# A change to a kernel

A Trainium2 kernel in raw Bass. Each change is traced through the code before it is run; then its result is given, and at the end why.

## The inputs

From the reference program:

~~~python
kernel_name = 'mk_macaron_d2_jaxref_r8_ac9f55'
~~~

The reference program's inputs, by name, type and shape:

~~~text
L0_attn_x: float32 [8, 256, 128]
L0_attn_W_f: float32 [384, 128]
L0_attn_b_f: float32 [384]
L0_attn_W_down: float32 [128, 192]
L0_ffn_W_router: float32 [8, 128]
L0_ffn_W_gate: float32 [8, 512, 128]
L0_ffn_W_up: float32 [8, 512, 128]
L0_ffn_W_down: float32 [8, 128, 512]
L1_attn_Wq: float32 [128, 128]
L1_attn_bq: float32 [128]
L1_attn_Wk: float32 [128, 128]
L1_attn_bk: float32 [128]
L1_attn_Wv: float32 [128, 128]
L1_attn_bv: float32 [128]
L1_attn_Wo: float32 [128, 128]
L1_attn_bo: float32 [128]
L1_ffn_Wg: float32 [16, 128]
L1_ffn_W1: float32 [16, 128, 128]
L1_ffn_b1: float32 [16, 128]
L1_ffn_W2: float32 [16, 128, 128]
L1_ffn_b2: float32 [16, 128]
L1_ffn_W3: float32 [16, 128, 128]
L1_ffn_b3: float32 [16, 128]
~~~

## The kernel

This version passes the check below. Parts that the changes do not touch are left out, as marked.

~~~python
from contextlib import ExitStack
import numpy as np
import concourse.bass as bass
import concourse.mybir as mybir
P = 128
TOK = 2048
SEQ = 256
CH = 4
CT = TOK // CH
TI = CT // P
NB = CT // SEQ
D = 128
E0, F0, FB = 8, 512, 4
E1 = 16
GR = 4
H, HD = 16, 8
HG = 4
EH = 192
MROW = 28
SCALE = 1.0 / float(np.sqrt(np.float32(HD)))
EPS = 1e-5
S0N, S1N = E0 * FB, E1
LAG = 4
C_ID, C_IOTA, C_TRI, C_MLQ, C_MLK, C_POW, C_EPS = 0, 128, 144, 160, 161, 162, 166
C_MASK1, C_MASK2, C_END = 170, 298, 426
JOBS = [("F1", c) for c in range(CH)] + [("F2", c) for c in range(CH)] \
     + [("G1", c) for c in range(CH)] + [("G2", c) for c in range(CH)]
def job_of(stage, c):
    return JOBS.index((stage, c))
def first_step(j):
    return S0N * min(j, 8) + S1N * max(j - 8, 0)
def steps(j):
    return S0N if j < 8 else S1N
def norm_pieces(stage, c):
    return [(n, stage, c) for n in ("ln_stats", "ln_rstd", "ln_scale", "ln_transpose", "ln_hi", "ln_lo")]
def weigh_pieces(stage, c):
    names = ["route_logits"]
    names += ["f_top", "f_gap", "f_places", "f_gates"] if stage[0] == "F" else \
        ["g_exp", "g_sigmoid", "g_groups", "g_choose", "g_top", "g_places", "g_weights"]
    return [(n, stage, c) for n in names + ["route_transpose", "route_out"]]
def route_pieces(stage, c):
    return norm_pieces(stage, c) + weigh_pieces(stage, c)
def attention_pieces(c):
    units = NB * HG
    out = []
    for i in range(2 * HG):
        out += [("att_qk", c, i)] + ([("att_qk_hi", c, i - 1), ("att_qk_split", c, i - 1)] if i else [])
    out += [("att_v", c, 0), ("att_qk_hi", c, 2 * HG - 1), ("att_qk_split", c, 2 * HG - 1), ("att_v_out", c, 0)]
    out += [("att_keys", c, 0)]
    for p in range(3):
        out += [("att_max", c, 0, p), ("att_max_out", c, 0, p)]
    out += [("att_keys", c, 1), ("att_shift", c, 0), ("att_shift_out", c, 0)]
    tail = []
    for u in range(units):
        more = u + 1 < units
        body = [("att_exp", c, u, 0)]
        for p in range(3):
            body += [("att_max", c, u + 1, p)] * more + [("att_exp_out", c, u, p)]
            body += [("att_exp", c, u, p + 1)] * (p < 2) + [("att_max_out", c, u + 1, p)] * more
        body += [("att_keys", c, u + 2)] * (u + 2 < units)
        body += [("att_shift", c, u + 1), ("att_shift_out", c, u + 1)] * more
        if tail:
            mixed = []
            for k, piece in enumerate(body):
                mixed.append(piece)
                mixed += tail[k * len(tail) // len(body):(k + 1) * len(tail) // len(body)]
            body, tail = mixed, []
        out += body + [("att_pv", c, u), ("att_pv_out", c, u)]
        if (u + 1) % HG == 0:
            b = u // HG
            if b + 1 < NB:
                out += [("att_v", c, b + 1), ("att_v_out", c, b + 1)]
            for t in range(SEQ // P):
                tail += [(n, c, b, t) for n in ("att_gather", "att_norm", "att_turn", "att_turn_out", "att_out", "att_add")]
    return out + tail
def side_pieces(j):
    out = []
    if j < 3:
        out += route_pieces("F1", j + 1)
    if j == 0:
        return out
    stage, c = JOBS[j - 1]
    out += [("post_transpose", j - 1, 0), ("post_add", j - 1, 0)]
    if stage == "F1":
        out += norm_pieces("A", c)
        for k in range(2):
            out += [(n, c, k) for n in ("rec_project", "rec_gates", "rec_input", "rec_scan")]
        out += [("rec_down", c, 0), ("rec_add", c, 0)]
        out += route_pieces("F2", c)
    elif stage == "F2":
        out += route_pieces("G1", c)
    elif stage == "G1":
        out += norm_pieces("B", c) + attention_pieces(c) + route_pieces("G2", c)
    return out
NORMS = [("F1", 0)] + [(p[1], p[2]) for j in range(len(JOBS)) for p in side_pieces(j) if p[0] == "ln_stats"]
ROUTES = [x for x in NORMS if x[0] in ("F1", "F2", "G1", "G2")]
def build(nc, x_d, const_d, wf_d, wg_d, ws_d, wa_d, wfd_d, wo_d, bf_d, b13_d, b2_d, aug_d, bv_d, bo_d, out_d):
    f32, f32r, bf16, u32 = mybir.dt.float32, mybir.dt.float32r, mybir.dt.bfloat16, mybir.dt.uint32
    ALU, ACT, AX = mybir.AluOpType, mybir.ActivationFunctionType, mybir.AxisListType
    ctx = ExitStack()
    with ctx:
        def sb(name, shape, dt=f32):
            return ctx.enter_context(nc.sbuf_tensor(name, shape, dt))
        def ps(name):
            return ctx.enter_context(nc.psum_tensor(name, [P, 512], f32))
        def sem(name):
            return ctx.enter_context(nc.semaphore(name))
        x = sb("x", [P, CH * TI, D])
        w_hi = sb("w_hi", [P, E0, 3 * F0], f32r)
        w_lo = sb("w_lo", [P, E0, 3 * F0], f32r)
        ws_hi = sb("ws_hi", [P, 536], f32r)
        ws_lo = sb("ws_lo", [P, 536], f32r)
        arena = sb("arena", [P, 2, 1536])
# ... lines 114 to 136 left out
        bf_half = sb("bf_half", [P, 4])
# ... lines 138 to 164 left out
        den = sb("den", [P, TI])
        rec = arena[:, :, :].rearrange("p a n -> p (a n)")
        r_a, r_z, r_g = (rec[:, i * CT:(i + 1) * CT] for i in range(3))
        r_h = [rec[:, (3 + k) * CT:(4 + k) * CT] for k in range(2)]
        prob = rec[:, 0:3 * CT]
        o_pad = rec[:, 3 * CT:5 * CT].rearrange("p (g t) -> p g t", g=HG)
        wh = w_hi[:, 4:8, :].rearrange("p a n -> p (a n)")
        wl = w_lo[:, 4:8, :].rearrange("p a n -> p (a n)")
# ... lines 173 to 179 left out
        w_scr = nc.dram_tensor("w_scr", (len(JOBS), E1, CT), f32, kind="Internal").ap()
        pg = [ps(f"pg{i}") for i in range(2)]
        pu = [ps(f"pu{i}") for i in range(2)]
        pacc = ps("pacc")
        pa, pb, pc = ps("pa"), ps("pb"), ps("pc")
        consts_in, smalls_in, x_in = sem("consts_in"), sem("smalls_in"), [sem(f"x_in{i}") for i in range(CH)]
        staged = [sem(f"staged{i}") for i in range(2)]
        w_split = sem("w_split")
        ws_split = sem("ws_split")
        setup_dve = sem("setup_dve")
        dve_chain, pool_chain = sem("dve_chain"), sem("pool_chain")
        gate_mm, up_mm, down_mm = sem("gate_mm"), sem("up_mm"), sem("down_mm")
        silu_done, weighted, hid_done, hi_done, lo_done = (
            sem(n) for n in ("silu_done", "weighted", "hid_done", "hi_done", "lo_done"))
        wbc_in = [sem(f"wbc_in{i}") for i in range(4)]
        wTm_in, b2_mm = sem("wTm_in"), sem("b2_mm")
        y_out, y_turned, x_added = sem("y_out"), sem("y_turned"), sem("x_added")
        ln_mv, ln_rs, ln_nrm, ln_T, ln_hi, ln_lo = (
            sem(n) for n in ("ln_mv", "ln_rs", "ln_nrm", "ln_T", "ln_hi", "ln_lo"))
        lg_mm, lg_read, lg_act, act_exp, w_tm, wT_mm, wT_out, w_stored = (
            sem(n) for n in ("lg_mm", "lg_read", "lg_act", "act_exp", "w_tm", "wT_mm", "wT_out", "w_stored"))
        rec_mm, rec_sig, rec_h, rec_y, rec_x = (sem(n) for n in ("rec_mm", "rec_sig", "rec_h", "rec_y", "rec_x"))
        qk_mm, qk_rd, qk_res = sem("qk_mm"), sem("qk_rd"), sem("qk_res")
        v_mm, v_out = sem("v_mm"), sem("v_out")
        k_zero, k_apart = sem("k_zero"), sem("k_apart")
        s1_mm, s1_max, m_T, q_shift, s2_mm, s2_exp, pv_mm, pv_out = (
            sem(n) for n in ("s1_mm", "s1_max", "m_T", "q_shift", "s2_mm", "s2_exp", "pv_mm", "pv_out"))
        o_T, o_nrm, o_T2, o_T2out, att_y, att_x = (
            sem(n) for n in ("o_T", "o_nrm", "o_T2", "o_T2out", "att_y", "att_x"))
        stored = sem("stored")
        block = ctx.enter_context(nc.Block())
        smalls = [(wfd[:, :, :], wfd_d), (wo[:, :], wo_d), (bf[:, :], bf_d), (b13[:, :, :], b13_d), (b2[:, :], b2_d),
                  (bv[:, :], bv_d.to_broadcast([P, D])), (bo[:, :], bo_d)]
        def nth_norm(stage, c):
            return NORMS.index((stage, c)) + 1
        def nth_route(stage, c):
            return ROUTES.index((stage, c)) + 1
        def norm_target(stage, c):
            if stage in ("A", "B"):
                return a_hi[:, :], a_lo[:, :]
            return n_hi[:, c * CT:(c + 1) * CT], n_lo[:, c * CT:(c + 1) * CT]
        def x_ready(eng, stage, c):
            if stage == "F1":
                eng.wait_ge(x_in[c], 16)
            elif stage == "F2":
                eng.wait_ge(rec_x, c + 1)
            elif stage == "G2":
                eng.wait_ge(att_x, 4 * (c + 1))
            else:
                eng.wait_ge(x_added, {"A": 0, "G1": 4, "B": 8}[stage] + c + 1)
        def place(j):
            pieces = side_pieces(j)
            skip = 3 * (LAG + 1) if j else 0
            at = {}
            for k, piece in enumerate(pieces):
                at.setdefault(skip + k * (3 * steps(j) - skip) // len(pieces), []).append(piece)
            return at
        placed = [place(j) for j in range(len(JOBS))]
        def pieces_at(j, i, subs):
            return [piece for s in subs for piece in placed[j].get(3 * i + s, [])]
        @block.tensor
        def _(pe):
            def mm3(out, lh, ll, rh, rl, start=True, stop=True):
                nc.tensor.matmul(out, lh, rh, start=start, stop=False)
                nc.tensor.matmul(out, lh, rl, start=False, stop=False)
                return nc.tensor.matmul(out, ll, rh, start=False, stop=stop)
            reader = {"pa": None, "pb": None, "pc": None}
            def take(bank):
                if reader[bank] is not None:
                    pe.wait_ge(*reader[bank])
            def ln_transpose(stage, c):
                n = nth_norm(stage, c)
                pe.wait_ge(ln_nrm, n)
                take("pa")
                for t in range(TI):
                    last = nc.tensor.transpose(pa[:, t * P:(t + 1) * P], nrm[:, t, :], ident)
                last.then_inc(ln_T, 1)
                reader["pa"] = (ln_lo, n)
            def route_logits(stage, c):
                n = nth_norm(stage, c)
                e, off = (E0, 512) if stage[0] == "F" else (E1, 520)
                pe.wait_ge(ln_hi, n)
                pe.wait_ge(ln_lo, n)
                take("pb")
                for t in range(TI):
                    s = slice(c * CT + t * P, c * CT + (t + 1) * P)
                    last = mm3(pb[:, t * e:(t + 1) * e], n_hi[:, s], n_lo[:, s], ws_hi[:, off:off + e], ws_lo[:, off:off + e])
                last.then_inc(lg_mm, 1)
                reader["pb"] = (lg_read, nth_route(stage, c))
            def route_transpose(stage, c):
                n = nth_route(stage, c)
                e = E0 if stage[0] == "F" else E1
                pe.wait_ge(w_tm, n)
                take("pb")
                for t in range(TI):
                    last = nc.tensor.transpose(pb[0:e, t * P:(t + 1) * P], wtm[:, t, 0:e], ident)
                last.then_inc(wT_mm, 1)
                reader["pb"] = (wT_out, n)
            def post_transpose(j, _):
                pe.wait_ge(y_out, j + 1)
                take("pc")
                for t in range(TI):
                    last = nc.tensor.transpose(pc[:, t * P:(t + 1) * P], y_fm[:, t * P:(t + 1) * P], ident)
                last.then_inc(y_turned, 1)
                reader["pc"] = (x_added, j + 1)
            def rec_project(c, k):
                pe.wait_ge(ln_hi, nth_norm("A", c))
                pe.wait_ge(ln_lo, nth_norm("A", c))
                for i, (name, bank) in enumerate((("pa", pa), ("pb", pb))):
                    take(name)
                    o = (2 * k + i) * P
                    last = mm3(bank[:, :], ws_hi[:, o:o + P], ws_lo[:, o:o + P], a_hi[:, :], a_lo[:, :])
                    reader[name] = (rec_sig, 3 * (2 * c + k) + 2) if i == 0 else (rec_h, 2 * c + k + 1)
                last.then_inc(rec_mm, 1)
            def rec_down(c, _):
                pe.wait_ge(rec_h, 2 * (c + 1))
                take("pc")
                for t in range(TI):
                    s = slice(t * P, (t + 1) * P)
                    nc.tensor.matmul(pc[:, s], r_h[0][:, s], wfd[:, 0, :], start=True, stop=False)
                    last = nc.tensor.matmul(pc[:, s], r_h[1][0:EH - P, s], wfd[0:EH - P, 1, :], start=False, stop=True)
                last.then_inc(rec_y, 1)
                reader["pc"] = (rec_x, c + 1)
            def att_qk(c, i):
                if i == 0:
                    pe.wait_ge(ln_hi, nth_norm("B", c))
                    pe.wait_ge(ln_lo, nth_norm("B", c))
                    pe.wait_ge(w_split, E0 + 6)
                g, what = i // 2, i % 2
                name, bank = (("pa", pa), ("pb", pb))[what]
                take(name)
                o = (what * HG + g) * P
                mm3(bank[:, :], wa_hi[:, o:o + P], wa_lo[:, o:o + P], a_hi[:, :], a_lo[:, :], stop=False)
                nc.tensor.matmul(bank[:, :], aug_hi[:, o:o + P], pos_r, start=False, stop=False)
                nc.tensor.matmul(bank[:, :], aug_lo[:, o:o + P], pos_r, start=False, stop=True).then_inc(qk_mm, 1)
                reader[name] = (qk_res, 8 * c + i + 1)
            def att_v(c, b):
                take("pc")
                for t in range(SEQ // P):
                    s = slice(b * SEQ + t * P, b * SEQ + (t + 1) * P)
                    last = mm3(pc[:, t * P:(t + 1) * P], a_hi[:, s], a_lo[:, s], wa_hi[:, 1024:1152], wa_lo[:, 1024:1152])
                last.then_inc(v_mm, 1)
                reader["pc"] = (v_out, 2 * c + b + 1)
            def att_max(c, u, p):
                b, g = divmod(u, HG)
                nth = 3 * (8 * c + u) + p
                name, bank = "pa", pa
                if p == 0:
                    pe.wait_ge(k_apart, 2 * (8 * c + u + 1))
                take(name)
                heads = range(4) if p == 0 else range(2 * p - 2, 2 * p)
                w = P if p == 0 else SEQ
                for i, h in enumerate(heads):
                    t0 = b * SEQ + (0 if p == 0 else P)
                    nc.tensor.matmul(bank[:, i * w:(i + 1) * w], q_r[:, g, t0:t0 + P],
                                     k_one[:, u % 2, h, 0:w], start=True, stop=False)
                    last = nc.tensor.matmul(bank[:, (i + 1) * w - P:(i + 1) * w], ident_b[:, :], mask1_b[:, :],
                                            start=False, stop=True)
                last.then_inc(s1_mm, 1)
                reader[name] = (s1_max, nth + 1)
            def att_shift(c, u):
                pe.wait_ge(s1_max, 3 * (8 * c + u + 1))
                take("pb")
                for t in range(SEQ // P):
                    last = nc.tensor.transpose(pb[:, t * P:(t + 1) * P], mpad[:, t, :], ident)
                last.then_inc(m_T, 1)
                reader["pb"] = (q_shift, 8 * c + u + 1)
            def att_exp(c, u, p):
                b, g = divmod(u, HG)
                nth = 3 * (8 * c + u) + p
                name, bank = "pb", pb
                if p == 0:
                    pe.wait_ge(q_shift, 8 * c + u + 1)
                take(name)
                heads = range(4) if p == 2 else range(2 * p, 2 * p + 2)
                w = P if p == 2 else SEQ
                for i, h in enumerate(heads):
                    s0 = P if p == 2 else 0
                    nc.tensor.matmul(bank[:, i * w:(i + 1) * w], k_one[:, u % 2, h, s0:s0 + P],
                                     qs_r[:, u % 2, SEQ - w:SEQ], start=True, stop=False)
                    last = nc.tensor.matmul(bank[:, i * w:i * w + P], ident_b[:, :], mask2_b[:, :],
                                            start=False, stop=True)
                last.then_inc(s2_mm, 1)
                reader[name] = (s2_exp, nth + 1)
            def att_pv(c, u):
                b, g = divmod(u, HG)
                pe.wait_ge(s2_exp, 3 * (8 * c + u + 1))
                if g == 0:
                    pe.wait_ge(v_out, 2 * c + b + 1)
                take("pc")
                for h in range(4):
# ... lines 371 to 376 left out
                reader["pc"] = (pv_out, 8 * c + u + 1)
            def att_gather(c, b, t):
                k = 2 * (2 * c + b) + t
                pe.wait_ge(pv_out, 4 * (2 * c + b + 1))
                take("pc")
                for g in range(HG):
                    last = nc.tensor.transpose(pc[:, g * P:(g + 1) * P], o_pad[:, g, t * P:(t + 1) * P], ident)
                last.then_inc(o_T, 1)
                reader["pc"] = (o_nrm, k + 1)
            def att_turn(c, b, t):
                k = 2 * (2 * c + b) + t
                take("pc")
                nc.tensor.transpose(pc[:, 0:P], o_tm[:, :, :].rearrange("p h d -> p (h d)"), ident).then_inc(o_T2, 1)
                reader["pc"] = (o_T2out, k + 1)
            def att_out(c, b, t):
                k = 2 * (2 * c + b) + t
                take("pc")
                nc.tensor.matmul(pc[:, 0:P], o_fm[:, :], wo[:, :], start=True, stop=False)
                nc.tensor.matmul(pc[:, 0:P], ones_row[:, :], bo[:, :], start=False, stop=True).then_inc(att_y, 1)
                reader["pc"] = (att_x, k + 1)
# ... lines 397 to 400 left out
            def run(j, i, sub):
                for name, *args in pieces_at(j, i, [sub]):
                    if name in mine:
                        mine[name](*args)
            def weights(j, i):
                if j < 8:
                    e, f = divmod(i, FB)
                    part = lambda w, k: w[:, e, k * F0 + f * P:k * F0 + (f + 1) * P]
                    return [(part(w_hi, k), part(w_lo, k)) for k in range(3)], e + 1
                q, r = divmod(i, 4)
                part = lambda w, k: w[:, q, r * 3 * P + k * P:r * 3 * P + (k + 1) * P]
                return [(part(w_hi, k), part(w_lo, k)) for k in range(3)], E0 + q + 1
            def down(n):
                j = n // S0N if n < 8 * S0N else 8 + (n - 8 * S0N) // S1N
                i = n - first_step(j)
                if i == 0 and j:
                    pe.wait_ge(y_out, j)
                first = i == 0
                if first and j >= 8:
                    pe.wait_ge(wTm_in, 16 * (j - 7))
                    nc.tensor.matmul(pacc[:, :], b2[:, :], wTm[:, :], start=True, stop=False).then_inc(b2_mm, 1)
                    first = False
                w, _ = weights(j, i)
                pe.wait_ge(lo_done, n + 1)
                mm3(pacc[:, :], w[2][0], w[2][1], h_hi[:, n % 4, :], h_lo[:, n % 4, :], start=first,
                    stop=i == steps(j) - 1).then_inc(down_mm, 1)
            pe.wait_ge(consts_in, 16)
            pe.wait_ge(ws_split, 1)
            pe.wait_ge(setup_dve, 1)
            for name, *args in route_pieces("F1", 0):
                if name in mine:
                    mine[name](*args)
            for j in range(len(JOBS)):
                c = JOBS[j][1]
                s = slice(c * CT, (c + 1) * CT)
                pe.wait_ge(ln_lo, nth_norm(*JOBS[j]))
                for i in range(steps(j)):
                    n = first_step(j) + i
                    w, split = weights(j, i)
                    pe.wait_ge(w_split, split)
                    if n >= 2:
                        pe.wait_ge(silu_done, n - 1)
                    mm3(pg[n % 2][:, :], *w[0], n_hi[:, s], n_lo[:, s]).then_inc(gate_mm, 1)
                    run(j, i, 0)
                    if n >= 2:
                        pe.wait_ge(hid_done, n - 1)
                    mm3(pu[n % 2][:, :], *w[1], n_hi[:, s], n_lo[:, s]).then_inc(up_mm, 1)
                    run(j, i, 1)
# ... lines 449 to 456 left out
        def _(act):
            def ln_hi_part(stage, c):
                n = nth_norm(stage, c)
                act.wait_ge(ln_T, n)
                nc.scalar.activation(norm_target(stage, c)[0], pa[:, :], ACT.Copy).then_inc(ln_hi, 1)
            def f_gap(stage, c):
                act.wait_ge(lg_act, nth_route(stage, c))
                nc.scalar.activation(egap[:, :], gap[:, :], ACT.Exp).then_inc(act_exp, 1)
            def g_exp(stage, c):
                act.wait_ge(lg_mm, nth_route(stage, c))
                nc.scalar.activation(lg[:, :, :], pb[:, 0:TI * E1].rearrange("p (t e) -> p t e", t=TI), ACT.Exp,
                                     scale=-1.0).then_inc(lg_read, 1)
            def route_out(stage, c):
                n = nth_route(stage, c)
                e = E0 if stage[0] == "F" else E1
                act.wait_ge(wT_mm, n)
                if n > 1:
                    act.wait_ge(w_stored, 16 * (n - 1))
                nc.scalar.activation(wT[0:e, :], pb[0:e, :], ACT.Copy).then_inc(wT_out, 1)
                act.wait_ge(wT_out, n)
                act.dma_start(w_scr[job_of(stage, c), 0:e, :], wT[0:e, :]).then_inc(w_stored, 16)
            def rec_gates(c, k):
                m = 2 * c + k
                act.wait_ge(rec_mm, m + 1)
                if m:
                    act.wait_ge(rec_h, m)
                else:
                    act.wait_ge(w_split, E0)
                nc.scalar.activation(r_a, pa[:, :], ACT.Sigmoid, bias=bf_neg[:, 2 * k:2 * k + 1],
                                     scale=-1.0).then_inc(rec_sig, 1)
                nc.scalar.activation(r_z, pa[:, :], ACT.Sigmoid, bias=bf[:, 2 * k:2 * k + 1]).then_inc(rec_sig, 1)
                nc.scalar.activation(r_g, pb[:, :], ACT.Sigmoid, bias=bf[:, 2 * k + 1:2 * k + 2]).then_inc(rec_sig, 1)
            def att_qk_hi(c, i):
                g, what = i // 2, i % 2
                act.wait_ge(qk_mm, 8 * c + i + 1)
                nth = 8 * c + i
                if nth >= 2:
                    act.wait_ge(qk_res, nth - 1)
                nc.scalar.activation(qk_hi[:, i % 2, :], (pa, pb)[what][:, :], ACT.Copy).then_inc(qk_rd, 1)
            def att_keys(c, u):
                b, g = divmod(u, HG)
                act.wait_ge(qk_res, 8 * c + 2 * g + 2)
                act.wait_ge(k_zero, 1)
                if 8 * c + u >= 2:
                    act.wait_ge(s2_mm, 3 * (8 * c + u - 1))
                for h in (0, 1):
                    r = slice(32 * h, 32 * h + 32)
                    last = nc.scalar.activation(k_one[r, u % 2, h, :], k_r[r, g, b * SEQ:(b + 1) * SEQ].bitcast(f32), ACT.Copy)
                last.then_inc(k_apart, 1)
            def att_exp_out(c, u, p):
                nth = 3 * (8 * c + u) + p
                bank = pb
                act.wait_ge(s2_mm, nth + 1)
                if p == 0 and 8 * c + u:
                    act.wait_ge(pv_mm, 8 * c + u)
                nc.scalar.activation(prob[:, p * CT:(p + 1) * CT], bank[:, :], ACT.Exp, scale=SCALE).then_inc(s2_exp, 1)
            def att_pv_out(c, u):
                g = u % HG
                act.wait_ge(pv_mm, 8 * c + u + 1)
                if g == 0 and 8 * c + u:
                    act.wait_ge(o_T, 2 * ((8 * c + u) // HG))
                nc.scalar.activation(o_pad[:, g, :], pc[:, 0:SEQ], ACT.Copy).then_inc(pv_out, 1)
            def att_turn_out(c, b, t):
                k = 2 * (2 * c + b) + t
                act.wait_ge(o_T2, k + 1)
                if k:
                    act.wait_ge(att_y, k)
                nc.scalar.activation(o_fm[:, :], pc[:, 0:P], ACT.Copy).then_inc(o_T2out, 1)
            mine = dict(ln_hi=ln_hi_part, f_gap=f_gap, g_exp=g_exp, route_out=route_out, rec_gates=rec_gates,
                        att_qk_hi=att_qk_hi, att_keys=att_keys, att_exp_out=att_exp_out, att_pv_out=att_pv_out,
                        att_turn_out=att_turn_out)
            def round_hidden(n):
                act.wait_ge(weighted, n + 1)
                if n >= 4:
                    act.wait_ge(down_mm, n - 3)
                nc.scalar.activation(h_hi[:, n % 4, :], hid[:, n % 4, :], ACT.Copy).then_inc(hi_done, 1)
            def take_sum(j):
                act.wait_ge(down_mm, first_step(j + 1))
                if j:
                    act.wait_ge(y_turned, j)
                nc.scalar.activation(y_fm[:, :], pacc[:, :], ACT.Copy).then_inc(y_out, 1)
            act.wait_ge(smalls_in, 16 * len(smalls))
            for name, *args in route_pieces("F1", 0):
                if name in mine:
                    mine[name](*args)
            for j in range(len(JOBS)):
                for i in range(steps(j)):
                    n = first_step(j) + i
# ... lines 545 to 560 left out
        def _(pool):
            chain = [0]
            def link(ins):
                chain[0] += 1
                ins.then_inc(pool_chain, 1)
                pool.wait_ge(pool_chain, chain[0])
            def ln_rstd(stage, c):
                n = nth_norm(stage, c)
                pool.wait_ge(ln_mv, n)
                link(nc.gpsimd.tensor_tensor(rstd[:, :], mv[:, :, 1], const[:, C_EPS:C_EPS + TI], ALU.add))
                nc.gpsimd.tensor_tensor(rstd[:, :], rstd[:, :], const[:, C_POW:C_POW + TI], ALU.pow).then_inc(ln_rs, 1)
            mine = dict(ln_rstd=ln_rstd)
            def run(j, i, subs):
                for name, *args in pieces_at(j, i, subs):
                    if name in mine:
                        mine[name](*args)
            pool.wait_ge(consts_in, 16)
            for name, *args in route_pieces("F1", 0):
                if name in mine:
                    mine[name](*args)
            for j in range(len(JOBS)):
                for i in range(steps(j)):
                    n = first_step(j) + i
                    run(j, i, (0,))
                    pool.wait_ge(hid_done, n + 1)
                    if j < 8:
                        load = n // FB
                    else:
                        load = 8 * E0 + (n - 8 * S0N)
                    pool.wait_ge(wbc_in[load % 4], 16 * (load // 4 + 1))
                    nc.gpsimd.tensor_tensor(hid[:, n % 4, :], hid[:, n % 4, :], wbc[:, load % 4, :],
                                            ALU.mult).then_inc(weighted, 1)
                    run(j, i, (1, 2))
        @block.vector
        def _(dve):
            chain = [0]
            def link(ins):
                chain[0] += 1
                ins.then_inc(dve_chain, 1)
                dve.wait_ge(dve_chain, chain[0])
            tt, ts = nc.vector.tensor_tensor, nc.vector.tensor_scalar
            def ln_stats(stage, c):
                n = nth_norm(stage, c)
                x_ready(dve, stage, c)
                if n > 1:
                    dve.wait_ge(ln_rs, n - 1)
                for t in range(TI):
                    last = nc.vector.bn_stats(stats[:, t, :], x[:, c * TI + t, :])
                link(last)
                for t in range(TI):
                    last = nc.vector.bn_aggr(mv[:, t, :], stats[:, t, :])
                last.then_inc(ln_mv, 1)
            def ln_scale(stage, c):
                n = nth_norm(stage, c)
                dve.wait_ge(ln_rs, n)
                dve.wait_ge(ln_mv, n)
                if n > 1:
                    dve.wait_ge(ln_T, n - 1)
                for t in range(TI):
                    last = ts(nrm[:, t, :], x[:, c * TI + t, :], mv[:, t, 0:1], rstd[:, t:t + 1], ALU.subtract, ALU.mult)
                last.then_inc(ln_nrm, 1)
            def ln_lo_part(stage, c):
                n = nth_norm(stage, c)
                dve.wait_ge(ln_hi, n)
                hi, lo = norm_target(stage, c)
                tt(lo, pa[:, :], hi.bitcast(f32), ALU.subtract).then_inc(ln_lo, 1)
            def top_of(values, e):
                for t in range(TI):
                    last = nc.vector.max(top[:, t, :], values[:, t, 0:e])
                link(last)
                for t in range(TI):
                    last = nc.vector.max_index(topi[:, t, :], top[:, t, :], values[:, t, 0:e])
                link(last)
                link(nc.vector.tensor_copy(topf[:, :, :], topi[:, :, :]))
            def places(e, k):
                iota = const[:, C_IOTA:C_IOTA + e].unsqueeze(1).unsqueeze(3).to_broadcast([P, TI, e, k])
                want = topf[:, :, 0:k].unsqueeze(2).to_broadcast([P, TI, e, k])
                link(tt(hot[:, :, 0:e, 0:k], iota, want, ALU.is_equal))
            def f_top(stage, c):
                n = nth_route(stage, c)
                dve.wait_ge(lg_mm, n)
                nc.vector.tensor_copy(lg[:, :, 0:E0], pb[:, 0:TI * E0].rearrange("p (t e) -> p t e", t=TI)).then_inc(lg_read, 1)
                dve.wait_ge(lg_read, n)
                top_of(lg, E0)
                tt(gap[:, :], top[:, :, 1], top[:, :, 0], ALU.subtract).then_inc(lg_act, 1)
            def f_places(stage, c):
                places(E0, 2)
            def f_gates(stage, c):
                n = nth_route(stage, c)
                dve.wait_ge(act_exp, n)
                link(ts(den[:, :], egap[:, :], 1.0, None, ALU.add))
                link(nc.vector.reciprocal(gk[:, :, 0], den[:, :]))
                link(tt(gk[:, :, 1], gk[:, :, 0], egap[:, :], ALU.mult))
                link(tt(hot[:, :, 0:E0, 0:2], hot[:, :, 0:E0, 0:2],
                        gk[:, :, :].unsqueeze(2).to_broadcast([P, TI, E0, 2]), ALU.mult))
                if n > 1:
                    dve.wait_ge(wT_mm, n - 1)
                nc.vector.tensor_reduce(wtm[:, :, 0:E0], hot[:, :, 0:E0, 0:2], AX.X, ALU.add).then_inc(w_tm, 1)
            def g_sigmoid(stage, c):
                n = nth_route(stage, c)
                dve.wait_ge(lg_read, n)
                link(ts(lg[:, :, :], lg[:, :, :], 1.0, None, ALU.add))
                link(nc.vector.reciprocal(sc[:, :, :], lg[:, :, :]))
            s4 = sc[:, :, :].rearrange("p t (g e) -> p t g e", g=GR)
            m4 = lg[:, :, :].rearrange("p t (g e) -> p t g e", g=GR)
            def g_groups(stage, c):
                link(nc.vector.tensor_reduce(gmax[:, :, :], s4, AX.X, ALU.max))
                other = gmax[:, :, :].unsqueeze(2).to_broadcast([P, TI, GR, GR])
                own = gmax[:, :, :].unsqueeze(3).to_broadcast([P, TI, GR, GR])
                before = const[:, C_TRI:C_TRI + GR * GR].rearrange("p (a b) -> p a b", a=GR).unsqueeze(1) \
                    .to_broadcast([P, TI, GR, GR])
                link(tt(gcmp[:, :, :, :], other, own, ALU.is_gt))
                link(tt(gcmq[:, :, :, :], other, own, ALU.is_equal))
                link(tt(gcmq[:, :, :, :], gcmq[:, :, :, :], before, ALU.mult))
                link(tt(gcmp[:, :, :, :], gcmp[:, :, :, :], gcmq[:, :, :, :], ALU.add))
            def g_choose(stage, c):
                link(nc.vector.tensor_reduce(gsel[:, :, :], gcmp[:, :, :, :], AX.X, ALU.add))
                link(ts(gsel[:, :, :], gsel[:, :, :], 1.5, None, ALU.is_lt))
                link(ts(gsel1[:, :, :], gsel[:, :, :], 1.0, None, ALU.subtract))
                link(tt(m4, s4, gsel[:, :, :].unsqueeze(3).to_broadcast([P, TI, GR, 4]), ALU.mult))
                link(tt(m4, m4, gsel1[:, :, :].unsqueeze(3).to_broadcast([P, TI, GR, 4]), ALU.add))
            def g_top(stage, c):
                top_of(lg, E1)
            def g_places(stage, c):
                places(E1, 4)
            def g_weights(stage, c):
                n = nth_route(stage, c)
                link(nc.vector.tensor_reduce(lg[:, :, :], hot[:, :, :, :], AX.X, ALU.add))
                link(tt(sc[:, :, :], sc[:, :, :], lg[:, :, :], ALU.mult))
                link(nc.vector.tensor_reduce(den[:, :], sc[:, :, :], AX.X, ALU.add))
                link(nc.vector.reciprocal(gap[:, :], den[:, :]))
                link(ts(gap[:, :], gap[:, :], 2.5, None, ALU.mult))
                dve.wait_ge(wT_mm, n - 1)
                tt(wtm[:, :, :], sc[:, :, :], gap[:, :].unsqueeze(2).to_broadcast([P, TI, E1]), ALU.mult).then_inc(w_tm, 1)
            def post_add(j, _):
                c = JOBS[j][1]
                dve.wait_ge(y_turned, j + 1)
                xs = x[:, c * TI:(c + 1) * TI, :].rearrange("p t d -> p (t d)")
                nc.vector.scalar_tensor_tensor(xs, pc[:, :], 0.5, xs, ALU.mult, ALU.add).then_inc(x_added, 1)
            def rec_input(c, k):
                m = 2 * c + k
                dve.wait_ge(rec_sig, 3 * (m + 1))
                link(nc.vector.scalar_tensor_tensor(r_g, pb[:, :], bf_half[:, 2 * k + 1:2 * k + 2], r_g, ALU.add, ALU.max))
                link(tt(r_g, r_g, r_z, ALU.mult))
            def rec_scan(c, k):
                if c:
                    dve.wait_ge(rec_y, c)
                for b in range(NB):
                    s = slice(b * SEQ, (b + 1) * SEQ)
                    last = nc.vector.tensor_tensor_scan(r_h[k][:, s], r_a[:, s], r_g[:, s], 0.5, ALU.mult, ALU.add)
                last.then_inc(rec_h, 1)
            def rec_add(c, _):
                dve.wait_ge(rec_y, c + 1)
                xs = x[:, c * TI:(c + 1) * TI, :].rearrange("p t d -> p (t d)")
                tt(xs, pc[:, :], xs, ALU.add).then_inc(rec_x, 1)
            def att_qk_split(c, i):
                g, what = i // 2, i % 2
                dve.wait_ge(qk_rd, 8 * c + i + 1)
                if c:
                    dve.wait_ge(pv_mm, 8 * c)
                ml = const[:, (C_MLQ, C_MLK)[what]:(C_MLQ, C_MLK)[what] + 1]
                nc.vector.scalar_tensor_tensor((q_r, k_r)[what][:, g, :], qk_hi[:, i % 2, :].bitcast(f32), ml,
                                               (pa, pb)[what][:, :], ALU.mult, ALU.add).then_inc(qk_res, 1)
            def att_v_out(c, b):
                dve.wait_ge(v_mm, 2 * c + b + 1)
                if 2 * c + b:
                    dve.wait_ge(pv_mm, 4 * (2 * c + b))
                for t in range(SEQ // P):
                    last = tt(vpad[:, t, :, 0:HD], pc[:, t * P:(t + 1) * P].rearrange("p (h d) -> p h d", h=H),
                              bv[:, :].rearrange("p (h d) -> p h d", h=H), ALU.add)
                last.then_inc(v_out, 1)
            def att_keys(c, u):
                b, g = divmod(u, HG)
                dve.wait_ge(qk_res, 8 * c + 2 * g + 2)
                dve.wait_ge(k_zero, 1)
                if 8 * c + u >= 2:
                    dve.wait_ge(s2_mm, 3 * (8 * c + u - 1))
                for h in (2, 3):
                    r = slice(32 * h, 32 * h + 32)
                    last = nc.vector.tensor_copy(k_one[r, u % 2, h, :], k_r[r, g, b * SEQ:(b + 1) * SEQ])
                last.then_inc(k_apart, 1)
            def att_max_out(c, u, p):
                nth = 3 * (8 * c + u) + p
                bank = pa
                dve.wait_ge(s1_mm, nth + 1)
                if p == 0 and 8 * c + u:
                    dve.wait_ge(m_T, 8 * c + u)
                k, w = (4, P) if p == 0 else (2, SEQ)
                h0 = 0 if p < 2 else 2
                out = mpad[:, min(p, 1), :].rearrange("p (h r) -> p h r", r=32)[:, h0:h0 + k, MROW]
                nc.vector.tensor_reduce(out, bank[:, :].rearrange("p (h w) -> p h w", w=w), AX.X, ALU.max,
                                        negate=True).then_inc(s1_max, 1)
            def att_shift_out(c, u):
                b, g = divmod(u, HG)
                dve.wait_ge(m_T, 8 * c + u + 1)
                if 8 * c + u >= 2:
                    dve.wait_ge(s2_mm, 3 * (8 * c + u - 1))
                tt(qs_r[:, u % 2, :], pb[:, 0:SEQ], q_r[:, g, b * SEQ:(b + 1) * SEQ].bitcast(f32), ALU.add).then_inc(q_shift, 1)
            def att_norm(c, b, t):
                k = 2 * (2 * c + b) + t
                dve.wait_ge(o_T, k + 1)
                heads = pc[:, :].rearrange("p (h r) -> p h r", r=32)
                link(nc.vector.reciprocal(rden[:, :], heads[:, :, HD]))
                if k:
                    dve.wait_ge(o_T2, k)
                tt(o_tm[:, :, :], heads[:, :, 0:HD], rden[:, :].unsqueeze(2).to_broadcast([P, H, HD]), ALU.mult).then_inc(o_nrm, 1)
            def att_add(c, b, t):
                k = 2 * (2 * c + b) + t
                dve.wait_ge(att_y, k + 1)
                xs = x[:, c * TI + 2 * b + t, :]
                tt(xs, pc[:, 0:P], xs, ALU.add).then_inc(att_x, 1)
            mine = dict(ln_stats=ln_stats, ln_scale=ln_scale, ln_lo=ln_lo_part, f_top=f_top, f_places=f_places,
                        f_gates=f_gates, g_sigmoid=g_sigmoid, g_groups=g_groups, g_choose=g_choose, g_top=g_top,
                        g_places=g_places, g_weights=g_weights, post_add=post_add, rec_input=rec_input,
                        rec_scan=rec_scan, rec_add=rec_add, att_qk_split=att_qk_split, att_v_out=att_v_out,
                        att_keys=att_keys, att_max_out=att_max_out, att_shift_out=att_shift_out,
                        att_norm=att_norm, att_add=att_add)
            def run(j, i, subs):
                for name, *args in pieces_at(j, i, subs):
                    if name in mine:
                        mine[name](*args)
            def split_block(k, hi, lo, width):
                dve.wait_ge(staged[k % 2], 16 * (k // 2 + 1))
                src = arena[:, k % 2, 0:width]
                link(nc.vector.tensor_copy(hi, src))
                tt(lo, src, hi.bitcast(f32), ALU.subtract).then_inc(w_split, 1)
            dve.wait_ge(consts_in, 16)
            dve.wait_ge(smalls_in, 16 * len(smalls))
            nc.vector.tensor_copy(ident_b[:, :], ident)
            nc.vector.tensor_copy(mask1_b[:, :], const[:, C_MASK1:C_MASK1 + P])
# ... lines 791 to 794 left out
            nc.vector.memset(mpad[:, :, :], 0.0)
            nc.vector.memset(k_one[:, :, :, :].bitcast(f32), 0.0).then_inc(k_zero, 1)
            link(nc.vector.memset(ones_row[:, :], 1.0))
            nc.vector.memset(vpad[:, :, :, HD:HD + 1], 1.0).then_inc(setup_dve, 1)
# ... lines 799 to 821 left out
            def rest_of_hidden(n):
                dve.wait_ge(hi_done, n + 1)
                tt(h_lo[:, n % 4, :], hid[:, n % 4, :], h_hi[:, n % 4, :].bitcast(f32), ALU.subtract).then_inc(lo_done, 1)
            split_block(1, w_hi[:, 0, :], w_lo[:, 0, :], 3 * F0)
            for j in range(len(JOBS)):
                for i in range(steps(j)):
# ... lines 828 to 835 left out
                    else:
                        nc.vector.scalar_tensor_tensor(hid[:, n % 4, :], pu[n % 2][:, :], b13[:, 1, i:i + 1],
                                                       gate[:, n % 2, :], ALU.add, ALU.mult).then_inc(hid_done, 1)
                    run(j, i, (1, 2))
                    if n >= 2:
# ... lines 841 to 846 left out
        def _(sp):
            def load_x(c):
                sp.dma_start(x[:, c * TI:(c + 1) * TI, :],
                             x_d[c * CT:(c + 1) * CT, :].rearrange("(t p) d -> p t d", p=P)).then_inc(x_in[c], 16)
            def stage(k):
                if k == 2:
                    sp.wait_ge(ws_split, 1)
                if k >= 3:
                    sp.wait_ge(w_split, k - 2)
                if k == E0 + 1:
                    sp.wait_ge(rec_y, CH)
                src = ws_d if k == 0 else wf_d[k - 1] if k <= E0 else wg_d[k - E0 - 1] if k < E0 + 5 \
                    else wa_d if k == E0 + 5 else aug_d
                sp.dma_start(arena[0:src.shape[0], k % 2, 0:src.shape[1]], src).then_inc(staged[k % 2], 16)
            def store(j):
                c = JOBS[j][1]
                sp.wait_ge(x_added, j + 1)
                sp.dma_start(out_d[c * CT:(c + 1) * CT, :].rearrange("(t p) d -> p t d", p=P),
                             x[:, c * TI:(c + 1) * TI, :]).then_inc(stored, 16)
            sp.dma_start(const[:, :], const_d).then_inc(consts_in, 16)
            load_x(0)
            stage(0)
            for dst, src in smalls:
                sp.dma_start(dst, src).then_inc(smalls_in, 16)
            stage(1)
            stage(2)
            for c in range(1, CH):
                load_x(c)
            load = 0
            for j in range(len(JOBS)):
                sp.wait_ge(w_stored, 16 * nth_route(*JOBS[j]))
                if j >= 8:
                    if j > 8:
                        sp.wait_ge(b2_mm, j - 8)
                    sp.dma_start(wTm[:, :], w_scr[j]).then_inc(wTm_in, 16)
                for e in range(E0 if j < 8 else E1):
                    if load >= 4:
                        old = load - 4
                        done = FB * (old + 1) if old < 8 * E0 else 8 * S0N + old - 8 * E0 + 1
                        sp.wait_ge(weighted, done)
                    sp.dma_start(wbc[:, load % 4, :], w_scr[j, e:e + 1, :].to_broadcast([P, CT])).then_inc(wbc_in[load % 4], 16)
                    load += 1
                    if j == 0 and e + 3 <= E0:
                        stage(e + 3)
                    if j == 7 and e in (0, 1):
                        stage(E0 + 1 + e)
                    if j == 7 and e in (4, 5):
                        stage(E0 - 1 + e)
                    if j == 8 and e in (0, 1):
                        stage(E0 + 5 + e)
                if j >= 13:
                    store(j - 1)
            store(len(JOBS) - 1)
            sp.wait_ge(stored, 16 * CH)
def _constants():
    c = np.zeros((P, C_END), np.float32)
# ... lines 903 to 914 left out
def _by_head(w):
    lead = w.shape[:-1]
    out = np.zeros(lead + (HG, 4, 4, HD), np.float32)
    out[..., 0:3, :] = w.reshape(lead + (HG, 4, 1, HD))
    return out.reshape(lead + (HG * P,))
def _added_rows(bq, bk):
    aug = np.zeros((2, 2, HG, 4, 32), np.float32)
    aug[0, 0] = _by_head(bq).reshape(HG, 4, 32)
    aug[0, 1] = _by_head(bk).reshape(HG, 4, 32)
    slope = (np.float32(2.0 ** (-8.0 / H)) ** np.arange(1, H + 1, dtype=np.float32)).reshape(HG, 4)
    slope = slope * np.sqrt(np.float32(HD))
    aug[0, 0, :, :, 24] = aug[0, 0, :, :, 25] = slope
    aug[1, 1, :, :, 24:26] = 1.0
    aug[1, 0, :, :, 26] = aug[1, 0, :, :, 27] = -slope
    aug[0, 1, :, :, 26:MROW + 1] = 1.0
    return aug.reshape(2, -1)
def kernel(**inputs):
# ... lines 932 to 951 left out
    pos = np.stack([np.ones(CT, np.float32), np.tile(np.arange(SEQ, dtype=np.float32), NB)])
# ... lines 953 to 960 left out
    for name, a in arrays.items():
        feed[f"in_{name}"] = np.ascontiguousarray(a)
        args.append(nc.dram_tensor(f"in_{name}", a.shape, mybir.dt.from_np(a.dtype), kind="ExternalInput").ap())
    args.append(nc.dram_tensor("out_x", (TOK, D), mybir.dt.float32, kind="ExternalOutput").ap())
# ... lines 965 to 968 left out
~~~

## The check

Each version is built for the chip and then run in the instruction-level simulator with its race detector on. The run must end, and the outputs must be finite and agree with the reference within bounds. A version can fail by a data race, a semaphore race, a deadlock, NaN or inf, wrong values, a read of memory that it has not written, or a refusal by the build. The simulator fills memory that was never written with NaN and refuses most reads of bytes that still belong to an earlier tile.

## Change 1, to the kernel above

~~~diff
--- before.py
+++ after.py
@@ -73,26 +73,61 @@
             for t in range(SEQ // P):
                 tail += [(n, c, b, t) for n in ("att_gather", "att_norm", "att_turn", "att_turn_out", "att_out", "att_add")]
     return out + tail
-def side_pieces(j):
-    out = []
-    if j < 3:
-        out += route_pieces("F1", j + 1)
+def lanes(j):
+    done = (LAG + 1) / steps(j)
+    post = [("post_transpose", j - 1, 0), ("post_add", j - 1, 0)]
     if j == 0:
+        return [(0, 1, route_pieces("F1", 1) + route_pieces("F1", 2))]
+    if j <= 4:
+        c = j - 1
+        early = ("F1", 3) if j == 1 else ("F2", j - 2)
+        rec = [(n, c, k) for k in range(2) for n in ("rec_project", "rec_gates", "rec_input", "rec_scan")]
+        return [(0, done, norm_pieces(*early)), (done, 1, weigh_pieces(*early)),
+                (done, 1, post + norm_pieces("A", c) + rec + [("rec_down", c, 0), ("rec_add", c, 0)])]
+    if j == 5:
+        return [(0, .45, route_pieces("F2", 3)), (done, .45, post), (.45, 1, route_pieces("G1", 0))]
+    if j <= 8:
+        return [(done, 1, post + route_pieces("G1", j - 5))]
+    if j == 9:
+        return [(done, 1, post + norm_pieces("B", 0))]
+    if j <= 13:
+        c = j - 10
+        out = [(0, 1, attention_pieces(c)), (done, done + .05, post)]
+        if c:
+            out += [(done + .05, .6, norm_pieces("G2", c - 1)), (.6, 1, weigh_pieces("G2", c - 1))]
+        if c < CH - 1:
+            out += [(.6, 1, norm_pieces("B", c + 1))]
         return out
-    stage, c = JOBS[j - 1]
-    out += [("post_transpose", j - 1, 0), ("post_add", j - 1, 0)]
-    if stage == "F1":
-        out += norm_pieces("A", c)
-        for k in range(2):
-            out += [(n, c, k) for n in ("rec_project", "rec_gates", "rec_input", "rec_scan")]
-        out += [("rec_down", c, 0), ("rec_add", c, 0)]
-        out += route_pieces("F2", c)
-    elif stage == "F2":
-        out += route_pieces("G1", c)
-    elif stage == "G1":
-        out += norm_pieces("B", c) + attention_pieces(c) + route_pieces("G2", c)
+    if j == 14:
+        return [(0, .9, route_pieces("G2", 3)), (done, .9, post)]
+    return [(done, 1, post)]
+FILLS = dict(ln_transpose="a", route_logits="b", route_transpose="b", post_transpose="c", rec_project="ab",
+             rec_down="c", att_qk="ab", att_v="c", att_max="a", att_shift="b", att_exp="b", att_pv="c",
+             att_gather="c", att_turn="c", att_out="c")
+FREES = dict(ln_lo="a", f_top="b", g_exp="b", route_out="b", post_add="c", rec_input="ab", rec_add="c",
+             att_qk_split="ab", att_v_out="c", att_max_out="a", att_shift_out="b", att_exp_out="b", att_pv_out="c",
+             att_norm="c", att_turn_out="c", att_add="c")
+def banks(table, piece):
+    found = table.get(piece[0], "")
+    return found[piece[2] % 2] if found and piece[0] in ("att_qk", "att_qk_split") else found
+def place(j):
+    total = 3 * steps(j)
+    queues = [[(total * (a + (b - a) * k / len(pieces)), piece) for k, piece in enumerate(pieces)]
+              for a, b, pieces in lanes(j)]
+    held, out, now = {}, {}, 0.0
+    while any(queues):
+        free = [(q[0][0], n) for n, q in enumerate(queues)
+                if q and all(held.get(x, n) == n for x in banks(FILLS, q[0][1]))]
+        where, n = min(free)
+        piece = queues[n].pop(0)[1]
+        now = max(now, where)
+        held.update((x, n) for x in banks(FILLS, piece))
+        for x in banks(FREES, piece):
+            held.pop(x, None)
+        out.setdefault(min(int(now), total - 1), []).append(piece)
     return out
-NORMS = [("F1", 0)] + [(p[1], p[2]) for j in range(len(JOBS)) for p in side_pieces(j) if p[0] == "ln_stats"]
+PLACED = [place(j) for j in range(len(JOBS))]
+NORMS = [("F1", 0)] + [(p[1], p[2]) for at in PLACED for g in sorted(at) for p in at[g] if p[0] == "ln_stats"]
 ROUTES = [x for x in NORMS if x[0] in ("F1", "F2", "G1", "G2")]
 def build(nc, x_d, const_d, wf_d, wg_d, ws_d, wa_d, wfd_d, wo_d, bf_d, b13_d, b2_d, aug_d, bv_d, bo_d, out_d):
     f32, f32r, bf16, u32 = mybir.dt.float32, mybir.dt.float32r, mybir.dt.bfloat16, mybir.dt.uint32
@@ -198,10 +233,10 @@
             sem(n) for n in ("ln_mv", "ln_rs", "ln_nrm", "ln_T", "ln_hi", "ln_lo"))
         lg_mm, lg_read, lg_act, act_exp, w_tm, wT_mm, wT_out, w_stored = (
             sem(n) for n in ("lg_mm", "lg_read", "lg_act", "act_exp", "w_tm", "wT_mm", "wT_out", "w_stored"))
-        rec_mm, rec_sig, rec_h, rec_y, rec_x = (sem(n) for n in ("rec_mm", "rec_sig", "rec_h", "rec_y", "rec_x"))
+        rec_mm, rec_sig, rec_read, rec_h, rec_y, rec_x = (sem(n) for n in ("rec_mm", "rec_sig", "rec_read", "rec_h", "rec_y", "rec_x"))
         qk_mm, qk_rd, qk_res = sem("qk_mm"), sem("qk_rd"), sem("qk_res")
         v_mm, v_out = sem("v_mm"), sem("v_out")
-        k_zero, k_apart = sem("k_zero"), sem("k_apart")
+        k_zero, k_apart1, k_apart2 = sem("k_zero"), sem("k_apart1"), sem("k_apart2")
         s1_mm, s1_max, m_T, q_shift, s2_mm, s2_exp, pv_mm, pv_out = (
             sem(n) for n in ("s1_mm", "s1_max", "m_T", "q_shift", "s2_mm", "s2_exp", "pv_mm", "pv_out"))
         o_T, o_nrm, o_T2, o_T2out, att_y, att_x = (
@@ -227,16 +262,8 @@
                 eng.wait_ge(att_x, 4 * (c + 1))
             else:
                 eng.wait_ge(x_added, {"A": 0, "G1": 4, "B": 8}[stage] + c + 1)
-        def place(j):
-            pieces = side_pieces(j)
-            skip = 3 * (LAG + 1) if j else 0
-            at = {}
-            for k, piece in enumerate(pieces):
-                at.setdefault(skip + k * (3 * steps(j) - skip) // len(pieces), []).append(piece)
-            return at
-        placed = [place(j) for j in range(len(JOBS))]
         def pieces_at(j, i, subs):
-            return [piece for s in subs for piece in placed[j].get(3 * i + s, [])]
+            return [piece for s in subs for piece in PLACED[j].get(3 * i + s, [])]
         @block.tensor
         def _(pe):
             def mm3(out, lh, ll, rh, rl, start=True, stop=True):
@@ -289,7 +316,7 @@
                     take(name)
                     o = (2 * k + i) * P
                     last = mm3(bank[:, :], ws_hi[:, o:o + P], ws_lo[:, o:o + P], a_hi[:, :], a_lo[:, :])
-                    reader[name] = (rec_sig, 3 * (2 * c + k) + 2) if i == 0 else (rec_h, 2 * c + k + 1)
+                    reader[name] = (rec_sig, 3 * (2 * c + k) + 2) if i == 0 else (rec_read, 2 * c + k + 1)
                 last.then_inc(rec_mm, 1)
             def rec_down(c, _):
                 pe.wait_ge(rec_h, 2 * (c + 1))
@@ -325,7 +352,8 @@
                 nth = 3 * (8 * c + u) + p
                 name, bank = "pa", pa
                 if p == 0:
-                    pe.wait_ge(k_apart, 2 * (8 * c + u + 1))
+                    pe.wait_ge(k_apart1, 8 * c + u + 1)
+                    pe.wait_ge(k_apart2, 8 * c + u + 1)
                 take(name)
                 heads = range(4) if p == 0 else range(2 * p - 2, 2 * p)
                 w = P if p == 0 else SEQ
@@ -502,7 +530,7 @@
                 for h in (0, 1):
                     r = slice(32 * h, 32 * h + 32)
                     last = nc.scalar.activation(k_one[r, u % 2, h, :], k_r[r, g, b * SEQ:(b + 1) * SEQ].bitcast(f32), ACT.Copy)
-                last.then_inc(k_apart, 1)
+                last.then_inc(k_apart1, 1)
             def att_exp_out(c, u, p):
                 nth = 3 * (8 * c + u) + p
                 bank = pb
@@ -700,7 +728,9 @@
             def rec_input(c, k):
                 m = 2 * c + k
                 dve.wait_ge(rec_sig, 3 * (m + 1))
-                link(nc.vector.scalar_tensor_tensor(r_g, pb[:, :], bf_half[:, 2 * k + 1:2 * k + 2], r_g, ALU.add, ALU.max))
+                nc.vector.scalar_tensor_tensor(r_g, pb[:, :], bf_half[:, 2 * k + 1:2 * k + 2], r_g, ALU.add,
+                                               ALU.max).then_inc(rec_read, 1)
+                dve.wait_ge(rec_read, m + 1)
                 link(tt(r_g, r_g, r_z, ALU.mult))
             def rec_scan(c, k):
                 if c:
@@ -738,7 +768,7 @@
                 for h in (2, 3):
                     r = slice(32 * h, 32 * h + 32)
                     last = nc.vector.tensor_copy(k_one[r, u % 2, h, :], k_r[r, g, b * SEQ:(b + 1) * SEQ])
-                last.then_inc(k_apart, 1)
+                last.then_inc(k_apart2, 1)
             def att_max_out(c, u, p):
                 nth = 3 * (8 * c + u) + p
                 bank = pa
~~~

### Trace

1. The diff, hunk by hunk.
   - `side_pieces` becomes `lanes`, `FILLS`, `FREES`, `banks` and a module-level `place`/`PLACED`. It reorders side pieces, and `NORMS`/`ROUTES` follow the new order. It touches pa, pb, pc, nrm, mv, rstd, a_hi/a_lo, n_hi/n_lo and lg.
   - `rec_read` is added, and `k_apart` becomes `k_apart1` and `k_apart2`.
   - The local `place` is removed and `pieces_at` reads `PLACED`.
   - The pb reader after `rec_project` becomes `rec_read`, 2c+k+1.
   - `att_max` waits on both k_apart semaphores at 8c+u+1.
   - ACT increments k_apart1 and DVE increments k_apart2.
   - `rec_input` increments rec_read in place of a link, then waits for it.

2. Does each job get its route in time? F1 1 and F1 2 are in job 0 and F1 3 in job 1. F2 0, 1, 2 are in jobs 2, 3, 4, and F2 3 and G1 0 in job 5. G1 1, 2, 3 are in jobs 6, 7, 8, and G2 0, 1, 2, 3 in jobs 11, 12, 13, 14. The consumers are F1 at 0–3, F2 at 4–7, G1 at 8–11 and G2 at 12–15, so each route precedes its consumer. Its order equals the JOBS order, so `w_stored` at `16 * nth_route` covers the row read.

3. Does each norm have its x? F2 c waits for rec_x c+1. For F2 0 in job 2, rec_add 0 was in job 1; for F2 3 in job 5, rec_add 3 was in job 4. G1 0 waits for x_added 5; `post_add(4)` sits near .30 of job 5, ahead of .45. B 0 in job 9 waits for 9, and its post is first in that lane. B 1 in job 10 waits for 10; `post_add(9)` is near slot 15, B at .6. G2 3 in job 14 waits for att_x 16, completed in job 13. These close.

4. Can two norms interleave and spoil mv, rstd or nrm? In jobs 1–4 the early norm has slots 0, 2.5, ... 12.5, and norm A comes after the post from 96·5/32 = 15. In job 11 the G2 norm runs from .3625 to about .56 and B starts at .6. Only `ln_transpose` can be held back, by bank a. Attention releases a at each `att_max_out`, three pieces after the fill in a list of 188; the older position then wins `min(free)`. The order holds.

5. Is a_hi overwritten too early? Norm B(c+1) writes it during attention c. Attention has 36 opening pieces, and units 0–3 take 17 each, so `att_v(c,1)` is index 104 of 188, about .55. `ln_transpose` for B is at .6 + .4·3/6 = .8. ACT waits for `ln_T`, incremented by a PE instruction after att_v. The Trainium skill's tensor engine page says matmuls start and complete in program order, so the read is finished.

6. n_hi[c]: F2 c is normalised in job c+2 after main job c; G1 c in job c+5 after job 4+c; G2 c in job c+11 after job 8+c. Each overwrite follows its `ln_T`, hence the earlier gate and up matmuls.

7. Can two lanes mix in one PSUM bank? `place` lets a lane fill only a bank that is free or its own. pa is released at ln_lo, the later of its two readers. pb is released at f_top, g_exp or route_out. `rec_project` takes a and b together. `att_qk` picks by `piece[2] % 2`, which is i. At run time `take` waits for the last reader. Could `min(free)` be empty? Only attention holds one bank while wanting another; norm, weigh and post lanes hold one and need no other before releasing it. No cycle.

8. Some waits relied on being adjacent. `att_turn` reads o_tm and waits only through reader pc = o_nrm. Could post_transpose replace that reader? Post is at slot 15 of 48, index about 59, while `att_gather` comes past index 106. No replacement. `att_out` is the same. `g_exp` writes lg with only lg_mm awaited: PE issued `route_logits` n after `route_transpose` n-1, which waited for w_tm n-1, later than every use of lg. No hole.

9. rec_read: `rec_input` waits for rec_sig 3(m+1), so the ACT read of pb is complete, then increments to m+1 on the DVE read itself. For m = 0 the value is 1 and for m = 7 it is 8, matching 2c+k+1. The wait before `tt(r_g, ...)` supplies the same-engine ordering that link gave; dve_chain counts only links and stays consistent. r_a and r_z are still guarded by rec_h m.

10. k_apart1 and k_apart2 have one incrementing engine each. At u = 0, c = 0 both must reach 1; at c = 3, u = 7 both must reach 32. This is stricter than the shared total, where one engine running ahead could supply the other's count. Two extra semaphores leave the total below the 256 on the core, of which some are reserved.

11. Deadlock against the main loop. Pieces now sit in slots 0–14 of jobs after the first, where `skip` kept them out. `take_sum(j-1)` waits for all of the previous job's down matmuls, and `down` at i == 0 waits for y_out. A piece placed across these could close a cycle if ACT took the sum on the wrong side of its `run`. Those ACT and PE loop lines are left out. In the printed code, post stays at slot 15 exactly (48·5/16 and 96·5/32), and early pieces need nothing from y_out. Nothing printed closes a cycle; this stays a residual risk.

12. Arena: `stage(E0 + 1)` still waits for rec_y 4, reached in job 4. Attention moves from job 9 to 10, later than w_split 14 was needed before. `post_add` and `att_add` both change x on DVE, in different chunks. Attention c+1 at slot 0 writes q_r only after pv_mm 8(c+1).

13. Weighing. No fault follows from the printed lines. The riskiest new access is the overwrite of a_hi/a_lo by norm B(c+1) under attention c; `act.wait_ge(ln_T, n)`, with att_v at .55 and the transpose at .8, closes it. The most probable failure, if any, would be a hang around slots 9–14. The forecast is a pass.

Verdict before the run: it passes the check (chance of passing: 83 in 100).

### Result

The version passed the check.

## Why change 1 passed

A near version failed with a semaphore race:

~~~text
SemaphoreRace: PE (I-4418) waits for semaphore $156 k_apart >= 2, which can be met by DVE (I-15042) (incremented it to 1), Activation (I-9897) (incremented it to 2) and also by Activation (I-9897) (incremented it to 2), Activation (I-9901) (incremented it to 3): on hardware the wait may pass after either.
~~~

From that version to this one:

~~~diff
--- before.py
+++ after.py
@@ -237,5 +237,5 @@
         qk_mm, qk_rd, qk_res = sem("qk_mm"), sem("qk_rd"), sem("qk_res")
         v_mm, v_out = sem("v_mm"), sem("v_out")
-        k_zero, k_apart = sem("k_zero"), sem("k_apart")
+        k_zero, k_apart1, k_apart2 = sem("k_zero"), sem("k_apart1"), sem("k_apart2")
         s1_mm, s1_max, m_T, q_shift, s2_mm, s2_exp, pv_mm, pv_out = (
             sem(n) for n in ("s1_mm", "s1_max", "m_T", "q_shift", "s2_mm", "s2_exp", "pv_mm", "pv_out"))
@@ -353,5 +353,6 @@
                 name, bank = "pa", pa
                 if p == 0:
-                    pe.wait_ge(k_apart, 2 * (8 * c + u + 1))
+                    pe.wait_ge(k_apart1, 8 * c + u + 1)
+                    pe.wait_ge(k_apart2, 8 * c + u + 1)
                 take(name)
                 heads = range(4) if p == 0 else range(2 * p - 2, 2 * p)
@@ -530,5 +531,5 @@
                     r = slice(32 * h, 32 * h + 32)
                     last = nc.scalar.activation(k_one[r, u % 2, h, :], k_r[r, g, b * SEQ:(b + 1) * SEQ].bitcast(f32), ACT.Copy)
-                last.then_inc(k_apart, 1)
+                last.then_inc(k_apart1, 1)
             def att_exp_out(c, u, p):
                 nth = 3 * (8 * c + u) + p
@@ -768,5 +769,5 @@
                     r = slice(32 * h, 32 * h + 32)
                     last = nc.vector.tensor_copy(k_one[r, u % 2, h, :], k_r[r, g, b * SEQ:(b + 1) * SEQ])
-                last.then_inc(k_apart, 1)
+                last.then_inc(k_apart2, 1)
             def att_max_out(c, u, p):
                 nth = 3 * (8 * c + u) + p
~~~

The weakest place is the PE wait before `att_max`, which needs both halves of `k_one` written: heads 0 and 1 by ACT, heads 2 and 3 by DVE. `attention_pieces` puts `("att_keys", c, 1)` right after unit 0's three max pieces. ACT's `att_keys` waits only for `qk_res`, `k_zero` and, from the third unit, `s2_mm`. None of these shows that PE has passed its wait for unit 0, or that DVE has made its increment for unit 0.

The near version had `pe.wait_ge(k_apart, 2 * (8 * c + u + 1))`. The message shows that wait at 2, with DVE (I-15042) taking the count to 1, and Activation (I-9897) and (I-9901) taking it to 2 and 3. Two ACT increments could therefore stand in for ACT plus DVE; the ACT pair is likely the key copies of units 0 and 1.

Here `k_apart1` is incremented by ACT alone and `k_apart2` by DVE alone, and PE waits for `8 * c + u + 1` on each, so neither engine can supply the other's count. The rule, that different increments must not be able to meet one wait, comes from the message.

The starting kernel passed with the shared `k_apart`. Its pieces lay at other slots of the main loop, whose ACT waits likely kept the engines in step; part of those lines is left out.

`rec_read` likewise keeps the early release of pb exact: it is incremented by the DVE read itself.

On a chip. No chip run of this version is shown, and a pass in the simulator leaves that open.

The trace in hindsight. Step 10 decided it: it named one engine running ahead and supplying the other's count, though step 13 ranked the a_hi overwrite as riskier.

Step 4 is false in "at each `att_max_out`, three pieces after the fill": in the opening the distance is one piece, and in an unmixed unit body it is three for p = 0 and 1 but two for p = 2. The conclusion stands, since each fill of a is still released.

The recounts hold: 188 pieces, `att_v(c,1)` at index 104, B's transpose at .8, both key semaphores ending at 32.

Step 11 rested on left-out ACT and PE loop lines. The result settles its doubt for the simulator: the run ended without deadlock.

To carry over. When a change moves pieces of work in a kernel where two engines increment one semaphore and a third waits for the sum, check whether one engine can reach its next increment with nothing ordering it after that wait or after the increments that the wait counts; a count per engine removes the doubt.
